# A change to a kernel

A Trainium2 kernel in raw Bass. Each change is traced through the code before it is run; then its result is given, and at the end why.

## The inputs

From the reference program:

~~~python
kernel_name = 'mk_decoder_preln_d1_seqx_r4_a8ff14'
~~~

The reference program's inputs, by name, type and shape:

~~~text
x: float32 [8, 512, 256]
ctx_1024: float32 [8, 512, 256]
L0_attn_Wqkv: float32 [256, 768]
L0_attn_bqkv: float32 [768]
L0_attn_Wln: float32 [256, 256]
L0_attn_bln: float32 [256]
L0_xattn_Wq: float32 [1024, 256]
L0_xattn_bq: float32 [1024]
L0_xattn_Wk: float32 [1024, 256]
L0_xattn_bk: float32 [1024]
L0_xattn_Wv: float32 [1024, 256]
L0_xattn_bv: float32 [1024]
L0_xattn_Wo: float32 [256, 1024]
L0_xattn_bo: float32 [256]
L0_ffn_router_w: float32 [256, 16]
L0_ffn_router_b: float32 [16]
L0_ffn_w1: float32 [16, 256, 512]
L0_ffn_b1: float32 [16, 512]
L0_ffn_w2: float32 [16, 512, 256]
L0_ffn_b2: float32 [16, 256]
~~~

## The kernel

This version passes the check below. Parts that the changes do not touch are left out, as marked.

~~~python
from contextlib import ExitStack
import numpy as np
import concourse.bass as bass
from concourse import mybir
F32 = mybir.dt.float32
F32R = mybir.dt.float32r
BF16 = mybir.dt.bfloat16
I32 = mybir.dt.int32
ACT = mybir.ActivationFunctionType
ALU = mybir.AluOpType
AX = mybir.AxisListType
P = 128
B, S, D = 8, 512, 256
N_TILES = S // P
KC = D // P
H, HD = 16, 64
INNER = H * HD
PAIRS = H // 2
E, TOPK, FF = 16, 4, 512
FC = FF // P
TOKENS = B * S
ALL_TILES = TOKENS // P
ROWS = 256
RT = ROWS // P
REGION = TOKENS + ROWS
MOE_TILES = (TOKENS * TOPK + E * (ROWS - 1)) // ROWS
SURE_BATCHES = B - 2
FULL_AT_LEAST = -(-(SURE_BATCHES * S * TOPK - E * (ROWS - 1)) // ROWS)
SURE_TILES = 24
assert SURE_TILES <= FULL_AT_LEAST
LATE_TILES = MOE_TILES - SURE_TILES
WE = KC * FF
ID, GATE = D, D + 1
PAY = D + 1 + E
PAD_STEP = PAY - D
GATE_AT = (0, 32, 64)
NY, NT = 3, 5
ADD_STEP = 16 * RT
ADDS_FROM = 16 * N_TILES * TOPK * ((B - 1) // NY)
LN_EPS, EPS_SUM, EPS_NORM = 1e-5, 1e-7, 1e-12
NEG = -1e30
class Signal:
    def __init__(self, nc, stack, name, events, step=1):
        self.sem = stack.enter_context(nc.semaphore(name))
        self.order = list(events)
        self.value = {event: (i + 1) * step for i, event in enumerate(self.order)}
        self.given, self.step = 0, step
    def go_on(self, events):
        self.value |= {event: (len(self.order) + i + 1) * self.step for i, event in enumerate(events)}
        self.order += events
        return self
    def of(self, event):
        assert self.order[self.given] == event, (self.sem, self.order[self.given], event)
        self.given += 1
        return self.sem
class Waits:
    def __init__(self, engine):
        self.engine, self.passed = engine, {}
    def wait_ge(self, signal, event, when=True):
        if when and self.passed.get(id(signal), 0) < signal.value[event]:
            self.engine.wait_ge(signal.sem, signal.value[event])
            self.passed[id(signal)] = signal.value[event]
class Phase:
    def __init__(self, nc, stack, sems, name):
        self.nc, self.stack, self.sems, self.name = nc, stack, sems, name
    def sb(self, name, shape, dtype=F32):
        return self.stack.enter_context(self.nc.sbuf_tensor(f"{self.name}_{name}", shape, dtype))
    def bank(self, name):
        return self.stack.enter_context(self.nc.psum_tensor(f"{self.name}_{name}", [P, 512], F32))
    def banks(self, name, n):
        return self.stack.enter_context(self.nc.psum_tensor(f"{self.name}_{name}", [P, n, 512], F32))
    def counts(self, name, events):
        return Signal(self.nc, self.sems, f"{self.name}_{name}", events)
    def landed(self, name, events):
        return Signal(self.nc, self.sems, f"{self.name}_{name}", events, 16)
class Ahead:
    def __init__(self, nc, stack, cT0, xT0):
        sb = lambda name, shape, dtype=F32: stack.enter_context(nc.sbuf_tensor(f"ahead_{name}", shape, dtype))
# ... lines 79 to 91 left out
class Kept:
    def __init__(self, nc, stack, ahead):
        sb = lambda name, shape, dtype=F32: stack.enter_context(nc.sbuf_tensor(f"kept_{name}", shape, dtype))
        self.xn3 = sb("xn3", [P, N_TILES, PAY])
        self.rows_i = [sb(f"rows{i}", [P, N_TILES, TOPK], I32) for i in range(2)]
        self.x_in = [sb(f"x{i}", [P, RT, PAY]) for i in range(2)]
        self.used, self.warm = sb("used", [P, E]), sb("warm", [P, 1])
        self.b1 = [sb(f"b1_{i}", [P, FC]) for i in range(2)]
        bits, wide = ahead.bits[:].rearrange("p a b -> p (a b)").bitcast(F32), RT * (PAY - D)
        self.b1T, self.scr = bits[:, 0:E * FC], bits[:, 2 * P:2 * P + 6 * E].rearrange("p (i e) -> p i e", e=E)
        self.tail = [bits[:, E * FC + i * wide:E * FC + (i + 1) * wide].rearrange("p (a c) -> p a c", a=RT) for i in range(NT)]
class Tables:
    def __init__(self, sb, scr):
        self.scr, self.scr_i, self.of_tile = scr, sb("scr_i", [P, E], I32), sb("of_tile", [P, 7])
    @staticmethod
    def of_part(part):
        return ["one", "up", "tiles_i", "tiles", *(("less",) if part else ()), "cum", "hit", "owner", "hit_tiles", "before",
                *(("some", "first", "behind", "here", "used", "owner_some") if part else ()), "row",
                *(("row_used",) if part else ()), ("meets", 1), ("meets", 2), *(("row_on",) if part else ()), "row_up", "row_at",
                *(("row_past", "row_some") if part else ("limit", "part_first", "part")),
                "owner_out", "row_out", ("landed", 1), ("landed", 2)]
    def count_tiles(self, dve, w, done, part, kept, count):
        one, tiles, cum = (self.scr[:, i, :] for i in range(3))
        mult, add, sub = ALU.mult, ALU.add, ALU.subtract
        dve.memset(one, 1.0).then_inc(done.of("one"), 1)
        dve.tensor_scalar(self.scr_i[:], count[:], float(part * (ROWS - 1)), None, add).then_inc(done.of("up"), 1)
        w.wait_ge(done, "up")
        dve.tensor_scalar(self.scr_i[:], self.scr_i[:], ROWS.bit_length() - 1, None, ALU.arith_shift_right
                          ).then_inc(done.of("tiles_i"), 1)
        w.wait_ge(done, "tiles_i")
# ... lines 122 to 127 left out
    def find_owners(self, dve, w, done, part, number, kept):
        one, tiles, cum, hit = (self.scr[:, i, :] for i in range(4))
        owner, before, row, some, meets_1, meets_2, used = (self.of_tile[:, i:i + 1] for i in range(7))
        mult, add, sub = ALU.mult, ALU.add, ALU.subtract
        w.wait_ge(done, "cum")
# ... lines 133 to 137 left out
        dve.tensor_reduce(before, tiles, AX.X, add).then_inc(done.of("before"), 1)
# ... lines 139 to 148 left out
    def find_rows(self, dve, w, done, part, number, kept, count):
        cum = self.scr[:, 2, :]
        owner, before, row, some, meets_1, meets_2, used = (self.of_tile[:, i:i + 1] for i in range(7))
        mult, add, sub = ALU.mult, ALU.add, ALU.subtract
        w.wait_ge(done, "owner_some" if part else "before")
        dve.tensor_tensor(row, number[:], before, op=sub).then_inc(done.of("row"), 1)
        w.wait_ge(done, "row")
        if part == 1:
            dve.tensor_tensor(row, row, some, op=mult).then_inc(done.of("row_used"), 1)
            w.wait_ge(done, "row_used")
        for back, meets in ((1, meets_1), (2, meets_2)):
            dve.tensor_scalar(meets, row, float(back - 1), float(ADD_STEP), ALU.is_le, mult).then_inc(done.of(("meets", back)), 1)
        w.wait_ge(done, ("meets", 2))
        if part == 1:
            dve.tensor_tensor(row, row, used, op=add).then_inc(done.of("row_on"), 1)
            w.wait_ge(done, "row_on")
        dve.tensor_scalar(row, row, float(ROWS), None, mult).then_inc(done.of("row_up"), 1)
        w.wait_ge(done, "row_up")
        dve.scalar_tensor_tensor(row, owner, float(REGION), row, op0=mult, op1=add).then_inc(done.of("row_at"), 1)
        w.wait_ge(done, "row_at")
        if part == 1:
            dve.tensor_tensor(row, row, count[:, 0:1], op=sub).then_inc(done.of("row_past"), 1)
            w.wait_ge(done, "row_past")
            dve.scalar_tensor_tensor(row, row, some, count[:, 0:1], op0=mult, op1=add).then_inc(done.of("row_some"), 1)
        else:
            dve.tensor_scalar(cum, cum, float(SURE_TILES), None, ALU.min).then_inc(done.of("limit"), 1)
# ... lines 175 to 177 left out
    def transpose(self, pe, w, done, bank, ident):
        w.wait_ge(done, done.order[-5])
        for i, column in enumerate((0, 2, 4, 5)):
            m = pe.transpose(bank[0:1, i * P:(i + 1) * P], self.of_tile[:, column:column + 1], ident[:])
        return m
    def give_out(self, dve, done, part, bank, ahead, routing):
        first, n = (0, SURE_TILES) if part == 0 else (SURE_TILES, LATE_TILES)
        dve.tensor_copy(routing["owner"][:, first:first + n], bank[0:1, 0:n]).then_inc(done.of("owner_out"), 1)
        dve.tensor_copy(routing["first_row"][:, first:first + n], bank[0:1, P:P + n]).then_inc(done.of("row_out"), 1)
        for back in (1, 2):
            skip = back if part == 0 else 0
            dve.tensor_tensor(routing["landed"][back - 1][:, first + skip:first + n], bank[0:1, (1 + back) * P + skip:(1 + back) * P + n],
                              ahead.landed_before[:, first + skip - back:first + n - back], op=ALU.add
                              ).then_inc(done.of(("landed", back)), 1)
def split3(a, b):
    (ah, al), (bh, bl) = a, b
    return ((al, bh), (ah, bl), (ah, bh))
def f32(ap):
    return ap.bitcast(F32)
def row_of(vector, n):
    return vector.rearrange("(a n) -> a n", a=1).broadcast_to([P, n])
def over_tiles(row, tiles):
    return row.rearrange("p (a c) -> p a c", a=1).broadcast_to([P, tiles, row.shape[1]])
def over_columns(ap, n):
    return ap.rearrange("p (t a) -> p t a", a=1).broadcast_to([P, ap.shape[1], n])
def first_attention(nc, sems, d, x1_dram, W, ahead, routing):
    with ExitStack() as stack:
# ... lines 205 to 234 left out
        T = [p.bank(f"T{i}") for i in range(2)]
        work = [p.bank(f"work{i}") for i in range(4)]
        KV, NB = p.bank("KV"), p.bank("NB")
# ... lines 238 to 322 left out
            def turn(key):
                i = turn_at[key]
                w.wait_ge(work_ev, turns[i - 4] if i >= 4 else None, i >= 4)
                return bank_of(key)
            def transpose_x(b):
                w.wait_ge(x_norm, b)
                for c in range(KC):
                    w.wait_ge(sqT_hi, (b - 2, c), b >= 2)
                    w.wait_ge(sqT_lo, (b - 2, c), b >= 2)
                    w.wait_ge(xT_lo, (b - 1, c), b == 1)
                    for t in range(N_TILES):
                        m = pe.transpose(T[c][:, t * P:(t + 1) * P], xn[:, t, c * P:(c + 1) * P], ident[:])
                    m.then_inc(xT_pe.of((b, c)), 1)
# ... lines 336 to 433 left out
            def transpose_x(b):
                w.wait_ge(work_pe, ("vv", b - 1, N_TILES - 1) if b >= 1 else None, b >= 1)
                for c in range(KC):
                    w.wait_ge(xT_pe, (b, c))
                    act.activation(xT[0][:, c, :], T[c][:], ACT.Copy).then_inc(xT_hi.of((b, c)), 1)
# ... lines 439 to 451 left out
            def split_v(b, u):
                ts = slice(2 * u, 2 * u + 2)
                w.wait_ge(work_ev, ("vv", b, 2 * u + 1))
                w.wait_ge(kv_pe, b - 2, b >= 2)
                act.activation(v[b % 2][0][:, ts, :], vv[:, ts, 0:D], ACT.Copy).then_inc(v_hi.of((b, u)), 1)
            def split_k(b, u):
                ts = slice(2 * u, 2 * u + 2)
                w.wait_ge(k2_ev, (b, u))
                w.wait_ge(kv_pe, b - 1, b >= 1)
                act.activation(k2s[0][:, ts, :], k2[:, ts, :], ACT.Copy).then_inc(k2_hi.of((b, u)), 1)
            def fourth(b, u):
                ts = slice(2 * u, 2 * u + 2)
                w.wait_ge(k2_ev, (b, u))
                w.wait_ge(nb_pe, b - 1, b >= 1)
                act.activation(k4[:, ts, :], k2[:, ts, :], ACT.Square).then_inc(k4_ev.of((b, u)), 1)
# ... lines 467 to 532 left out
            def find_mean(b):
                w.wait_ge(x_loaded[b % 3] if b < B else x1_back, b % B)
                w.wait_ge(x_norm, b - 1, b >= 1)
                for t in range(N_TILES):
                    i = dve.bn_stats(stats[:, t, :], x_of(b)[:, t, :])
                i.then_inc(x_stats.of(b), 1)
                w.wait_ge(x_stats, b)
                for t in range(N_TILES):
                    i = dve.bn_aggr(mv[:, t, :], stats[:, t, :])
                i.then_inc(x_mv.of(b), 1)
                w.wait_ge(x_mv, b)
                dve.tensor_scalar(rstd[:], mv[:, :, 1], LN_EPS, None, add).then_inc(x_var.of(b), 1)
            def normalise(b):
                w.wait_ge(x_rstd, b)
                w.wait_ge(xT_pe, (b - 1, KC - 1), b >= 1)
                for t in range(N_TILES):
                    i = dve.tensor_scalar(xn[:, t, :], x_of(b)[:, t, :], mv[:, t, 0:1], rstd[:, t:t + 1], sub, mult)
                i.then_inc(x_norm.of(b), 1)
            def transpose_x(b):
                w.wait_ge(work_pe, ("vv", b - 1, N_TILES - 1) if b >= 1 else None, b >= 1)
                for c in range(KC):
                    w.wait_ge(xT_hi, (b, c))
                    dve.tensor_tensor(xT[1][:, c, :], T[c][:], f32(xT[0][:, c, :]), op=sub).then_inc(xT_lo.of((b, c)), 1)
            def take_qk(b, t):
                w.wait_ge(b_mean_of, "centered")
                w.wait_ge(squared, (b - 1, t, "q4") if b >= 1 else None, b >= 1)
                w.wait_ge(work_pe, ("qk", b, t))
                dve.tensor_tensor(qk[:, t, :], bank_of(("qk", b, t))[:], bias[:, 0:512], op=add
                                  ).then_inc(work_ev.of(("qk", b, t)), 1)
            def take_vv(b, t):
                w.wait_ge(vl_bias, "sum")
                w.wait_ge(v_hi, (b - 1, t // 2), b >= 1)
                w.wait_ge(v_lo, (b - 1, t // 2), b >= 1)
                w.wait_ge(xb_ev, (b - 1, t // 2), b >= 1)
                w.wait_ge(work_pe, ("vv", b, t))
                dve.tensor_tensor(vv[:, t, :], bank_of(("vv", b, t))[:], bias[:, 512:1024], op=add
                                  ).then_inc(work_ev.of(("vv", b, t)), 1)
# ... lines 570 to 583 left out
            def split_k(b, u):
                ts = slice(2 * u, 2 * u + 2)
                w.wait_ge(kv_pe, b - 1, b >= 1)
                w.wait_ge(k2_hi, (b, u))
                dve.tensor_tensor(k2s[1][:, ts, :], k2[:, ts, :], f32(k2s[0][:, ts, :]), op=sub).then_inc(k2_lo.of((b, u)), 1)
            def weigh_q(b):
                r, aq = s4[b % 2], s2[b % 2][:, :, 0]
                w.wait_ge(s4_root, b)
                w.wait_ge(s2_inv, (b, 1))
                dve.tensor_tensor(r[:], r[:], aq, op=mult).then_inc(s4_a.of(b), 1)
                w.wait_ge(s4_a, b)
                dve.tensor_scalar(r[:], r[:], EPS_NORM, float(S) ** 0.5, ALU.max, mult).then_inc(s4_b.of(b), 1)
                w.wait_ge(s4_b, b)
                dve.reciprocal(r[:], r[:]).then_inc(s4_c.of(b), 1)
                w.wait_ge(s4_c, b)
                w.wait_ge(work_ev, ("y", b - 1, 1) if b >= 1 else None, b >= 1)
                dve.tensor_tensor(qf[:], r[:], aq, op=mult).then_inc(qf_ev.of(b), 1)
            def take_y(b, u):
                w.wait_ge(xb_ev, (b, u))
                w.wait_ge(qf_ev, b)
                w.wait_ge(x1_stored[b % 2], b - 2, b >= 2)
                w.wait_ge(work_pe, ("y", b, u))
                for t in (2 * u, 2 * u + 1):
                    i = dve.scalar_tensor_tensor(x1[b % 2][:, t, :], bank_of(("y", b, u))[:, (t % 2) * D:(t % 2 + 1) * D],
                                                 qf[:, t:t + 1], x_in[b % 3][:, t, :], op0=mult, op1=add)
                i.then_inc(work_ev.of(("y", b, u)), 1)
            def get_b2_ready():
                w.wait_ge(b2_in, len(GATE_AT) - 1)
                dve.tensor_copy(b2_hi[:], b2[:]).then_inc(b2_ready.of("cast"), 1)
                w.wait_ge(b2_ready, "cast")
                hi_rows, lo_rows = slice(0, GATE_AT[2]), slice(GATE_AT[2], P)
                dve.tensor_copy(ahead.b2s[hi_rows, :], b2[hi_rows]).then_inc(b2_ready.of("hi"), 1)
                dve.tensor_tensor(ahead.b2s[lo_rows, :], b2[lo_rows], f32(b2_hi[lo_rows]), op=sub).then_inc(b2_ready.of("lo"), 1)
            def repeat_halves():
                w.wait_ge(mask_set, "maskb")
                for odd in range(2):
                    for half_ in range(2):
                        mine, theirs = slice(HD * odd, HD * odd + HD), slice(HD * half_, HD * half_ + HD)
                        dve.tensor_copy(ahead.ident_of[mine, half_, :], identb[theirs])
                        i = dve.tensor_copy(ahead.mask_of[mine, half_, :], maskb[theirs])
                i.then_inc(halves_set.of(0), 1)
                w.wait_ge(small_in, "rb")
                dve.tensor_scalar(ahead.bqT[:], ahead.bqT[:], HD ** -0.5, None, mult).then_inc(bq_scaled.of(0), 1)
# ... lines 627 to 728 left out
        def gpsimd(pool):
            w = Waits(pool)
            def find_mean(b):
                w.wait_ge(x_var, b)
                pool.tensor_tensor(rstd[:], rstd[:], power[:], op=ALU.pow).then_inc(x_rstd.of(b), 1)
            def add_x(b, u):
                ts = slice(2 * u, 2 * u + 2)
                w.wait_ge(v_hi, (b, u))
                w.wait_ge(kv_pe, b - 2, b >= 2)
                pool.tensor_tensor(v[b % 2][1][:, ts, :], vv[:, ts, 0:D], f32(v[b % 2][0][:, ts, :]), op=ALU.subtract
                                   ).then_inc(v_lo.of((b, u)), 1)
                w.wait_ge(x_loaded[b % 3], b)
                w.wait_ge(x_norm, b)
                pool.tensor_tensor(x_in[b % 3][:, ts, :], vv[:, ts, D:512], x_in[b % 3][:, ts, :], op=ALU.add
                                   ).then_inc(xb_ev.of((b, u)), 1)
# ... lines 744 to 763 left out
            find_mean(1)
            for e_ in range(E):
                pool.memset(ahead.ebase[:, e_:e_ + 1], float(e_ * REGION + 1))
            pool.iota(ahead.number[:], [[0, 1]], base=0, channel_multiplier=1, allow_small_or_imprecise_dtypes=True)
            pool.iota(ahead.region[:], [[REGION, E]], base=0, channel_multiplier=0, allow_small_or_imprecise_dtypes=True)
# ... lines 769 to 793 left out
                    w.wait_ge(x_norm, B)
                    w.wait_ge(small_in, "rb")
                    pool.tensor_tensor(ahead.x1_0[:], ahead.x1_0[:], over_tiles(ahead.bo, N_TILES), op=ALU.add).then_inc(bo_added.of(0), 1)
                if b < B:
                    w.wait_ge(squared, (b, N_TILES - 1, "q4"))
                    pool.tensor_tensor(s4[b % 2][:], s4[b % 2][:], half[:], op=ALU.pow).then_inc(s4_root.of(b), 1)
                    add_x(b, 1)
        with nc.Block() as block:
            block.tensor(tensor)
            block.scalar(scalar)
            block.vector(vector)
            block.gpsimd(gpsimd)
            block.sync(sync)
        return x1_stored
BLOCKS = (3, 2, 1)
ROWS_OF = {3: (3,), 2: (2,), 1: (1, 0)}
PROB_AT = {3: 0, 2: 512, 1: 896, 0: 1152}
SCORE_COL = {3: 0, 2: 0, 1: 0, 0: 256}
MIN_COLS = 256
PROB_T_AT = {0: 0, 1: 512, 3: 896, 2: 1024}
TRIANGLE = 1280
TURNS = (((0, (0,)),), ((0, (1, 3)),), ((1, (0,)),), ((1, (1, 3)),), ((0, (2,)), (1, (2,))))
V_LATE = {2: 0, 3: 1, 4: 2, 5: 3}
V_EARLY = {0: 2, 1: 3}
V_NEXT = {5: 0, 7: 1}
LOAD_W2 = ((2, 4), (4, 8), (14, 16), (0, 2), (12, 14), (8, 10), (10, 12))
OF_LOAD = {e_: i for i, (first, last) in enumerate(LOAD_W2) for e_ in range(first, last)}
TURN_AT, LOW_BY_POOL = 14, (10, 13, 11)
CHAIN = {1: [("find3", B - 1)], 2: [("norm3", B - 1)], 3: [("transpose_x3", (B - 1, c)) for c in range(KC)], 4: [("route", B - 1)],
         5: [("choose", B - 1)], 6: [("mark", B - 1), ("weigh_gates", B - 1)], 7: [("place", B - 1)], 8: [("turn_gates", B - 1)],
         9: [("add_b2", (B - 1, 0))], 10: [("add_b2", (B - 1, 1))]}
ALONE = [at for steps in CHAIN.values() for at in steps if at[0] in ("transpose_x3", "route", "place", "turn_gates", "add_b2")]
ROUTE = ("logits", "top", "shift")
CHOOSE = ("sum", "inv", "prob", "top8")
MARK = ("guard", "marked", "mask", "mask16")
WEIGH = ("kept", "kept_sum", "kept_inv", "weight", "gate_hi", "gate_again", "gate_lo")
PLACE = ("pos", "count", "key", "key_masked", "key8")
ROUTING = {"route": ROUTE, "choose": CHOOSE, "mark": MARK, "weigh_gates": WEIGH, "place": PLACE}
SCATTERS, ALL_ROWS = 8, N_TILES * TOPK
SCATTER_AT = {7: ((0, 3), (1, 2), (2, 1)), 0: ((3, 3), (4, 2), (5, 1)), 1: ((6, 3), (7, 2))}
def attention_plan():
    plan = [("begin", None), ("project_k", 0), ("project_v", (0, 0)), ("project_q", 0), ("project_v", (0, 1))]
    high_w2, low_w2 = ((lambda *mine, step=step: [(step, e_) for e_ in mine]) for step in ("high_w2", "low_w2"))
    split_w2 = lambda *mine: high_w2(*mine) + low_w2(*mine)
    for n in range(B * PAIRS + 1):
        b, p = divmod(n, PAIRS)
        done, coming = b - 1, b + 1
        turns = [("turn", (n - 1, i)) for i in range(len(TURNS))] if n >= 1 else []
        finish = [("weigh", n - 1), ("keep", n - 1)] if n >= 1 else []
        sent = done if p == 7 else done - 1
        scatters = [("scatter", (sent, i, min(n, B * PAIRS - 1), blk)) for i, blk in SCATTER_AT.get(p, ())] if sent >= 0 else []
        if n == B * PAIRS:
            plan += [*turns, *split_w2(6, 7), *finish, *scatters]
            break
        gap, first, middle, second = [], [], [], []
# ... lines 849 to 867 left out
                       6: [("transpose_x", (coming, c)) for c in range(KC)]}.get(p, [])
            second += [("project_v", (2 * b + 2, V_NEXT[p]))] if p in V_NEXT else []
        else:
            second += {0: [("tables", 0)], 1: [("tables", 1)], 2: [("tables", 2), ("load_w2", 0)], 3: [("tables_turn", None)],
                       5: [*split_w2(2, 3), ("load_w2", 1), *((step, j) for j in range(2) for step in ("load_x", "load_w1"))],
                       6: [*split_w2(4, 5), *(("load_w2", i) for i in (2, 3))], 7: [*(("load_w2", i) for i in (4, 5, 6)), ("load_b1", None), *split_w2(14, 15)]}.get(p, [])
        start = [("project_v", (0, t)) for t in (2, 3)] if n == 0 else []
        plan += [("scores", (n, 3)), ("scores", (n, 2)), *start, *turns[0:2], ("soften", (n, 3)), *turns[2:4], ("soften", (n, 2))]
        plan += gap + [("even", (n, 3)), *turns[4:], ("even", (n, 2))]
        plan += [("project_k", n + 1)] if n + 1 < B * PAIRS else []
        plan += first
        plan += [("project_q", n + 1)] if n + 1 < B * PAIRS else []
        plan += [("scores", (n, 1)), ("soften", (n, 1)), *middle, ("even", (n, 1)), *second, *finish, *(split_w2(1) if n == B * PAIRS - 1 else []), *scatters]
    b, end = B - 1, B * PAIRS - 1
    plan += [("add_b2", (b - 1, 1)), ("store_x2", b - 1), ("split_w1", 0), ("turn_x", 0), ("load_x", 2), ("warm", None), *split_w2(10, 8, 13, 11),
             *(("scatter", (b - 1, i, end, 1)) for i, _ in SCATTER_AT[1]), ("output", (b, 1, 0)), ("output", (b, 1, 1)),
             ("load_w1", 2), ("split_w1", 1), ("load_w1", 3), *high_w2(0)]
    for j in range(MOE_TILES + 1):
        chain = CHAIN.get(j, [])
        steps = [("turn_x", j + 1), ("load_x", j + 3), ("turn_tables", None), *(high_w2(9, 12) + low_w2(0) if j == 0 else []),
                 ("hidden", j), *(low_w2(9, 12) if j == 0 else []), *chain[:1], ("split_w1", j + 2), ("load_w1", j + 4), ("results", j - 1), *chain[1:]]
        for step, at in steps:
            here = j == TURN_AT if step == "turn_tables" else (step, at) in chain or step[-3:] == "_w2" or 0 <= at < MOE_TILES
            plan += [(step, at)] if here else []
        plan += {8: [("count_tiles", None), ("pad_rows", None)], 10: [("find_owners", None)], 12: [("find_rows", None)],
                 11: [("store_x2", B - 1)], TURN_AT: [("give_tables", None)]}.get(j, [])
        plan += [("scatter_last", i) for i in (2 * (j - 8), 2 * (j - 8) + 1) if 0 <= i < ALL_ROWS]
        plan += [("pad", e_) for e_ in (2 * (j - 9), 2 * (j - 9) + 1) if 0 <= e_ < E]
    return plan
def cross_attention(nc, sems, spent, d, x1_dram, x1_stored, out, rows_dram, routing, W, projecting, ahead, kept, hold, plan):
    with ExitStack() as stack:
        p = Phase(nc, stack, sems, "xa")
        sb, signal, landed = p.sb, p.counts, p.landed
        upper = lambda name, shape: projecting.enter_context(nc.sbuf_tensor(f"xa_{name}", shape, F32R, side="right"))
        oT = tuple(sb(f"oT_{part}", [P, PAIRS // 2, S], F32R) for part in ("hi", "lo"))
        Wo = tuple(sb(f"Wo_{part}", [P, PAIRS, D], F32R) for part in ("hi", "lo"))
        cols = lambda n: sb(n, [P, N_TILES, D])
        ident, xn, ctx32, power = ahead.ident, ahead.xn, ahead.ctx32, ahead.power
        bqT, bkT, bvT, bo, rw, rb = ahead.bqT, ahead.bkT, ahead.bvT, ahead.bo, ahead.rw, ahead.rb
        ident_of, mask_of, tri, onesb = ahead.ident_of, ahead.mask_of, ahead.tri, ahead.onesb
        ebase, probs, sentinel, number = ahead.ebase, ahead.probs, ahead.sentinel, ahead.number
        region, landed_before, b2s = ahead.region, ahead.landed_before, ahead.b2s
        count = routing["count"]
        norm_of = lambda n: tuple(sb(f"ln{n}_{part}", shape) for part, shape in
                                  (("stats", [P, N_TILES, 6]), ("mv", [P, N_TILES, 2]), ("rstd", [P, N_TILES])))
        norms = {2: norm_of(2)}
        x1 = [ahead.x1_0, cols("x1_1")]
        xT = ahead.xT0
        cT = [ahead.cT0, tuple(upper(f"cT1{j}", [P, KC, S]) for j in range(2))]
        nmax = [sb(f"nmax{i}", [P, N_TILES, 2]) for i in range(2)]
        sums = [sb(f"sums{i}", [P, N_TILES, 2]) for i in range(2)]
        norms[3] = norm_of(3)
        xn3 = kept.xn3
        xn3T = xn[:].rearrange("p t c -> p (t c)").rearrange("p (k s) -> p k s", k=KC)
        small = lambda n, k=E: sb(n, [P, N_TILES, k])
# ... lines 923 to 932 left out
        own = lambda name, shape, dtype=F32: heads.enter_context(nc.sbuf_tensor(f"xa_{name}", shape, dtype))
# ... lines 934 to 946 left out
        SB = [p.banks(f"S{i}", 2) for i in range(2)]
# ... lines 948 to 956 left out
        turns = [(n, i) for n in pairs for i in range(len(TURNS))]
        v_tiles = [at for step, at in plan if step == "project_v"]
        gates_zero = signal("gates_zero", [0])
        Wo_in, Wo_hi, Wo_lo = landed("Wo_in", [0]), signal("Wo_hi", [0]), signal("Wo_lo", [0])
# ... lines 961 to 978 left out
        id_set = signal("id_set", batches)
        w2_in, w2_hi = [landed(f"w2_in{i}", [i]) for i in range(len(LOAD_W2))], signal("w2_hi", [at for step, at in plan if step == "high_w2"])
        low_w2, low_w2_pool = (signal(n, [at for step, at in plan if step == "low_w2" and (at in LOW_BY_POOL) == mine])
                               for n, mine in (("low_w2", False), ("low_w2_pool", True)))
        x3_pe, x3_ev = signal("x3_pe", blocks), signal("x3_ev", blocks)
        lg_pe, pos_pe, tables_pe = signal("lg_pe", batches), signal("pos_pe", batches), signal("tables_pe", [0])
        r_dve = signal("r_dve", [(at, n) for step, at in plan for n in ROUTING.get(step, ())])
        t_dve = signal("t_dve", Tables.of_part(0))
        b1_in = landed("b1_in", [0])
# ... lines 988 to 993 left out
        freed_by, alone_after, last_alone = [], {}, (s_exp, (B * PAIRS - 1, 1, 1))
        for step, at in plan:
            by = {"turn_gates": (gates_ev, at), "add_b2": (b2_ev, at), "transpose_x": (x_lo, at), "project_k": (k_lo, at), "project_q": (q_lo, at),
                  "project_v": (v_ev, at), "turn": (t_ev, at), "weigh": (o_lo, at), "output": (x2_ev, at),
# ... lines 998 to 1005 left out
        def bank(step, at):
            if (step, at) in alone_after:
                return SB[0][:, 1, :]
            return work[bank_of[step, at] % len(work)]
# ... lines 1010 to 1034 left out
        def tensor(pe, w, step, at):
            def work_bank(step, at):
                if (step, at) in alone_after:
                    w.wait_ge(*alone_after[step, at])
                    return bank(step, at)
                n = bank_of[step, at]
                if n >= len(work):
                    w.wait_ge(*freed_by[n - len(work)])
                return work[n % len(work)]
            if step == "transpose_x":
                b, c = at
                w.wait_ge(ln[2]["norm"], b)
                PJ = work_bank(step, at)
# ... lines 1048 to 1050 left out
            elif step in ("project_k", "project_q"):
# ... lines 1052 to 1061 left out
                PJ = work_bank(step, at)
# ... lines 1063 to 1067 left out
            elif step == "project_v":
# ... lines 1069 to 1072 left out
                PJ = work_bank(step, at)
# ... lines 1074 to 1102 left out
            elif step == "turn":
                n, turn = at
                w.wait_ge(s_norm, (n, 1))
                PJ = work_bank(step, at)
# ... lines 1107 to 1114 left out
            elif step == "weigh":
# ... lines 1116 to 1119 left out
                OB = work_bank(step, at)
# ... lines 1121 to 1128 left out
            elif step == "output":
# ... lines 1130 to 1135 left out
                PJ = work_bank(step, at)
# ... lines 1137 to 1142 left out
            elif step == "transpose_x3":
                b, c = at
                w.wait_ge(ln[3]["norm"], b)
                PJ = work_bank(step, at)
# ... lines 1147 to 1149 left out
            elif step == "route":
                b = at
                w.wait_ge(x3_ev, (b, KC - 1))
                PJ = work_bank(step, at)
# ... lines 1154 to 1158 left out
            elif step == "place":
                b = at
                w.wait_ge(r_dve, (b, "mask16"))
                PJ = work_bank(step, at)
# ... lines 1163 to 1169 left out
            elif step == "turn_gates":
                b = at
                w.wait_ge(r_dve, (b, "gate_lo"))
                PJ = work_bank(step, at)
# ... lines 1174 to 1176 left out
            elif step == "add_b2":
                b, u = at
                w.wait_ge(gates_ev, b)
                PJ = work_bank(step, at)
# ... lines 1181 to 1184 left out
            elif step == "tables_turn":
                PJ = work_bank(step, at)
# ... lines 1187 to 1281 left out
        def vector(dve, w, step, at):
            def stats_of(n, b, x):
                stats, mv, rstd = norms[n]
                w.wait_ge(ln[n]["norm"], b - 1, b - 1 in ln[n]["norm"].value)
                for t in range(N_TILES):
                    i = dve.bn_stats(stats[:, t, :], x[:, t, :])
                i.then_inc(ln[n]["stats"].of(b), 1)
                w.wait_ge(ln[n]["stats"], b)
                for t in range(N_TILES):
                    i = dve.bn_aggr(mv[:, t, :], stats[:, t, :])
                i.then_inc(ln[n]["mv"].of(b), 1)
                w.wait_ge(ln[n]["mv"], b)
                dve.tensor_scalar(rstd[:], mv[:, :, 1], LN_EPS, None, ALU.add).then_inc(ln[n]["var"].of(b), 1)
            def apply_norm(n, b, x, out):
                _, mv, rstd = norms[n]
                w.wait_ge(ln[n]["rstd"], b)
                for t in range(N_TILES):
                    i = dve.tensor_scalar(out[:, t, 0:D], x[:, t, :], mv[:, t, 0:1], rstd[:, t:t + 1], ALU.subtract,
                                          ALU.mult)
                i.then_inc(ln[n]["norm"].of(b), 1)
# ... lines 1302 to 1444 left out
            elif step == "place":
                b = at
                PJ = bank(step, at)
# ... lines 1448 to 1476 left out
        def gpsimd(pool, w, step, at):
# ... lines 1478 to 1505 left out
            elif step == "scatter":
                b, part, n, blk = at
                w.wait_ge(s_norm, (n, blk))
                for i in range(part * ALL_ROWS // SCATTERS, (part + 1) * ALL_ROWS // SCATTERS):
                    t, k = divmod(i, TOPK)
                    pool.indirect_dma_start(
                        rows_dram, bass.IndirectOffsetOnAxis(rows_i[b % 2][:, t, k:k + 1], 0), xn3[:, t, :], None
                    ).then_inc(scattered[of_batch(b)].of((b, t, k)), 16)
        engines = {"tensor": tensor, "scalar": scalar, "vector": vector, "gpsimd": gpsimd, "sync": sync}
# ... lines 1515 to 1517 left out
FEW, MORE, MORE_AT = 2, 4, 20
CHAIN_AT, CHAIN_END = 3, 12
LATE_ROOM = 536
def experts(nc, sems, d, rows_dram, out, routing, held, ahead, kept, gone):
    with ExitStack() as stack:
        p = Phase(nc, stack, sems, "ex")
        sb, signal, landed = p.sb, p.counts, p.landed
        W2_hi, W2_lo = held["w2_hi"], held["w2_lo"]
        ident, rows_i, xn3, pads = ahead.ident, kept.rows_i[(B - 1) % 2], kept.xn3, ahead.spare
        b1T, tail, sent = kept.b1T, kept.tail, gone["scattered"]
        as_w1 = lambda tile: tile[:].rearrange("p a b -> p (a b)").rearrange("p (k n) -> p k n", k=KC)
        two = lambda name, shape: tuple(sb(f"{name}{part}", shape, F32R) for part in range(2))
        xT_of, w1_of, h_of = (lambda i, name=name, shape=shape: two(f"{name}{i}", shape) for name, shape in
                              (("xT", [P, KC, ROWS]), ("w1_", [P, KC, FF]), ("hT", [P, FC, ROWS])))
        y_of = lambda i: sb(f"y{i}", [P, RT, D])
        xT1, w1_1 = xT_of(1), w1_of(1)
        h32, hT, y = sb("h32", [P, FC, ROWS]), [h_of(0), h_of(1)], [y_of(0), y_of(1)]
        b1 = kept.b1
        tables, pad_i = Tables(sb, kept.scr), sb("pad_i", [1, E], I32)
# ... lines 1537 to 1541 left out
        XB = [p.bank(f"X{i}") for i in range(2)]
        HB = [p.bank(f"H{i}") for i in range(4)]
        YB = [p.bank(f"Y{i}") for i in range(2)]
# ... lines 1545 to 1550 left out
        pad_set, pad_at = signal("pad_set", ["zero", "id"]), signal("pad_at", [0])
        padded = landed("padded", [(e_, a) for e_ in range(E) for a in range(RT)])
        t_dve, tables_pe = signal("t_dve", Tables.of_part(1)), signal("tables_pe", [0])
        scattered = landed("scattered", [(t, k) for t in range(N_TILES) for k in range(TOPK)])
# ... lines 1555 to 1558 left out
        w1_hi, w1_lo, b1_ev = (signal(n, tiles) for n in ("w1_hi", "w1_lo", "b1_ev"))
        w1_loaded = [landed(f"w1_loaded{i}", [j for j in tiles if buffer_of[j] == i]) for i in range(MORE)]
        h_pe, gelu, h_hi, h_lo = (signal(n, halves) for n in ("h_pe", "gelu", "h_hi", "h_lo"))
        y_pe, y_ev = signal("y_pe", tiles), signal("y_ev", tiles)
        bank_of = {j: 0 if CHAIN_AT <= j < CHAIN_END else j % 2 for j in tiles}
        x_bank = lambda j: XB[bank_of[j]]
        in_bank_before = {j: max((i for i in tiles[:j] if bank_of[i] == bank_of[j]), default=None) for j in tiles}
        end, last = B * PAIRS - 1, (N_TILES - 1, TOPK - 1)
        def sync(sp, w, step, j):
            if step == "load_x":
                w.wait_ge(gone["t_dve"], ("landed", 2))
                w.wait_ge(sent[gone["of_batch"](SURE_BATCHES - 1)], (SURE_BATCHES - 1, *last))
                w.wait_ge(sent[gone["of_batch"](B - 2)], (B - 2, *last), j >= SURE_TILES)
                w.wait_ge(scattered, last, j >= SURE_TILES or buffer_of[j] >= FEW)
                w.wait_ge(t_dve, ("landed", 2), j >= SURE_TILES)
                w.wait_ge(padded, (E - 1, RT - 1), j >= SURE_TILES)
                before = in_buffer_before[j]
                w.wait_ge(t_pe, before, before is not None)
                w.wait_ge(tail_set, before, before is not None)
                row = sp.value_load(row_i[0:1, j:j + 1], min_val=0, max_val=E * REGION - ROWS)
                sp.dma_start(x_in[buffer_of[j]][:], rows_dram[bass.ds(row, ROWS), :].rearrange("(p a) c -> p a c", p=P)
                             ).then_inc(x_loaded[buffer_of[j]].of(j), 16)
            elif step == "pad":
                w.wait_ge(pad_at, 0)
                w.wait_ge(pad_set, "id")
                row = sp.value_load(pad_i[0:1, j:j + 1], min_val=0, max_val=E * REGION - ROWS)
                for a in range(RT):
                    sp.dma_start(rows_dram[bass.ds(row, ROWS), :].rearrange("(p a) c -> p a c", p=P)[:, a, :],
                                 pads[:, a * PAD_STEP:a * PAD_STEP + PAY]).then_inc(padded.of((j, a)), 16)
            elif step == "load_w1":
                w.wait_ge(gone["t_dve"], ("landed", 2))
                w.wait_ge(gone["c_lo"], B - 1)
                w.wait_ge(gone["x2_ev"], (B - 2, 1, 1))
                w.wait_ge(t_dve, ("landed", 2), j >= SURE_TILES)
                before = in_buffer_before[j]
                w.wait_ge(w1_hi, before, before is not None)
                w.wait_ge(w1_lo, before, before is not None)
                w.wait_ge(gone["x2_out"], B - 1, j >= MORE_AT)
                own = sp.value_load(owner_i[0:1, j:j + 1], min_val=0, max_val=E - 1)
                sp.dma_start(w1_raw[buffer_of[j]], d['w1'][bass.ds(own, 1)].rearrange("a (k p) n -> p (a k) n", p=P)
                             ).then_inc(w1_loaded[buffer_of[j]].of(j), 16)
        def tensor(pe, w, step, j):
            if step == "turn_tables":
                w.wait_ge(x_hi, TURN_AT)
                w.wait_ge(x_lo, TURN_AT)
                tables.transpose(pe, w, t_dve, XB[0], ident).then_inc(tables_pe.of(0), 1)
            elif step == "turn_x":
                before = in_bank_before[j]
                w.wait_ge(x_loaded[buffer_of[j]], j)
                w.wait_ge(gone["s_exp"], (end, 1, 1))
                w.wait_ge(gone["b2_ev"], (B - 1, 1), j >= CHAIN_END)
                w.wait_ge(x_hi, before, before is not None)
                w.wait_ge(x_lo, before, before is not None)
                w.wait_ge(t_dve, ("landed", 2), j == TURN_AT + 2)
                for c in range(KC):
                    for a in range(RT):
                        m = pe.transpose(x_bank(j)[:, c * ROWS + a * P:c * ROWS + (a + 1) * P],
                                         x_in[buffer_of[j]][:, a, c * P:(c + 1) * P], ident[:])
                m.then_inc(t_pe.of(j), 1)
            elif step == "hidden":
# ... lines 1619 to 1626 left out
                for u in range(FC // 2):
                    bank = HB[2 * (j % 2) + u]
                    w.wait_ge(gelu, (j - 2, u), j >= 2)
                    for f in (2 * u, 2 * u + 1):
                        terms = [(ww, xx, c) for c in range(KC) for ww, xx in split3(w1[j % 2], xT[j % 2])]
                        for i, (ww, xx, c) in enumerate(terms):
                            m = pe.matmul(bank[:, (f % 2) * ROWS:(f % 2 + 1) * ROWS], ww[:, c, f * P:(f + 1) * P],
                                          xx[:, c, :], start=(i == 0), stop=(i == len(terms) - 1))
                    m.then_inc(h_pe.of((j, u)), 1)
            elif step == "results":
# ... lines 1637 to 1642 left out
                for a in range(RT):
                    terms = [(hh, W2, f) for f in range(FC) for hh, W2 in split3(hT[j % 2], (W2_hi, W2_lo))]
                    for i, (hh, W2, f) in enumerate(terms):
                        w.wait_ge(h_hi, (j, f // 2))
                        w.wait_ge(h_lo, (j, f // 2))
                        m = pe.matmul(bank[:, a * D:(a + 1) * D], hh[:, f, a * P:(a + 1) * P],
                                      W2[:, bass.ds(own * WE + f * D, D)],
                                      start=(i == 0), stop=(i == len(terms) - 1))
                m.then_inc(y_pe.of(j), 1)
        def scalar(act, w, step, j):
# ... lines 1653 to 1659 left out
            elif step == "hidden":
                w.wait_ge(b1_ev, j)
                for u in range(FC // 2):
# ... lines 1663 to 1665 left out
                    for f in (2 * u, 2 * u + 1):
                        i = act.activation(h32[:, f, :], HB[2 * (j % 2) + u][:, (f % 2) * ROWS:(f % 2 + 1) * ROWS],
                                           ACT.Gelu, bias=b1[j % 2][:, f:f + 1])
                    i.then_inc(gelu.of((j, u)), 1)
# ... lines 1670 to 1672 left out
            elif step == "results":
# ... lines 1674 to 1678 left out
                for a in range(RT):
                    i = act.activation(y[j % NY][:, a, :], YB[j % 2][:, a * D:(a + 1) * D], ACT.Copy,
                                       scale=tail[j % NT][:, a, bass.ds(own + GATE - D, 1)])
                i.then_inc(y_ev.of(j), 1)
        def vector(dve, w, step, j):
# ... lines 1684 to 1693 left out
            elif step == "split_w1":
# ... lines 1695 to 1705 left out
                own = dve.value_load(owner_i[0:1, j:j + 1], min_val=0, max_val=E - 1)
                dve.tensor_copy(b1[j % 2][:], b1T[:, bass.ds(own * FC, FC)]).then_inc(b1_ev.of(j), 1)
            elif step == "turn_x":
                w.wait_ge(x_loaded[buffer_of[j]], j)
                w.wait_ge(added[(j - NT) % NY], (j - NT, RT - 1), j >= NT)
                dve.tensor_copy(tail[j % NT], x_in[buffer_of[j]][:, :, D:PAY]).then_inc(tail_set.of(j), 1)
                w.wait_ge(x_hi, j)
                dve.tensor_tensor(xT[j % 2][1][:], x_bank(j)[:].rearrange("p (c s) -> p c s", c=KC),
# ... lines 1714 to 1720 left out
        def gpsimd(pool, w, step, j):
            if step == "scatter_last":
                t, k = divmod(j, TOPK)
                pool.indirect_dma_start(rows_dram, bass.IndirectOffsetOnAxis(rows_i[:, t, k:k + 1], 0), xn3[:, t, :], None
                                        ).then_inc(scattered.of((t, k)), 16)
            elif step == "pad_rows":
                pool.memset(pads[:], 0.0).then_inc(pad_set.of("zero"), 1)
                w.wait_ge(pad_set, "zero")
                for a in range(RT):
                    i = pool.iota(pads[:, ID + a * PAD_STEP:ID + a * PAD_STEP + 1].bitcast(I32), [[1, 1]], base=TOKENS + a,
                                  channel_multiplier=RT)
                i.then_inc(pad_set.of("id"), 1)
            elif step == "results":
# ... lines 1734 to 1745 left out
                for a in range(RT):
                    pool.indirect_dma_start(out, bass.IndirectOffsetOnAxis(tail[j % NT][:, a, 0:1].bitcast(I32), 0),
                                            y[j % NY][:, a, :], None, compute_op=ALU.add
                                            ).then_inc(added[j % NY].of((j, a)), 16)
# ... lines 1750 to 1753 left out
def routing_tiles(nc, stack):
    sb = lambda n, shape, dt=F32: stack.enter_context(nc.sbuf_tensor("routing_" + n, shape, dt))
    return {"count": sb("count", [P, E]), "owner": sb("owner", [1, MOE_TILES], I32),
            "landed": [sb(f"landed{i}", [1, MOE_TILES], I32) for i in range(2)],
            "first_row": sb("first_row", [1, MOE_TILES], I32)}
def decoder_layer(nc, d, out):
    with ExitStack() as stack:
        scratch = lambda n, shape: nc.dram_tensor(n, shape, F32, kind="Internal").ap()
        x1_dram = scratch("x1_rows", [B, P, N_TILES, D])
        rows_dram = scratch("expert_rows", [E * REGION, PAY])
        projecting = ExitStack()
        W = {name: tuple(projecting.enter_context(nc.sbuf_tensor(f"{name}_{part}", [P, KC, INNER], F32R, side="right"))
                         for part in ("hi", "lo")) for name in ("WkT", "WqT", "WvT")}
        cT0, xT0 = (tuple(projecting.enter_context(nc.sbuf_tensor(f"ahead_{name}_{part}", [P, KC, S], F32R, side="right"))
# ... lines 1768 to 1771 left out
        first = early.enter_context(nc.semaphore("first"))
        x1_stored = first_attention(nc, early, d, x1_dram, W, ahead, routing)
        spent = range(first.num, early.enter_context(nc.semaphore("spent")).num + 1)
        held = {}
        def hold(name):
            held[name] = stack.enter_context(nc.sbuf_tensor("experts_" + name, [P, E * WE], F32R, side="right"))
            return held[name]
        kept = Kept(nc, stack, ahead)
        plan = [*attention_plan(), ("finish", None)]
        attend, gone = cross_attention(nc, stack, spent, d, x1_dram, x1_stored, out, rows_dram, routing, W, projecting, ahead, kept,
                                       hold, plan)
        early.close()
        apply_experts = experts(nc, stack, d, rows_dram, out, routing, held, ahead, kept, gone)
        def tensor(pe):
            w = Waits(pe)
            for step, at in plan:
                attend["tensor"](pe, w, step, at)
                apply_experts["tensor"](pe, w, step, at)
        def scalar(act):
            w = Waits(act)
            for step, at in plan:
                attend["scalar"](act, w, step, at)
                apply_experts["scalar"](act, w, step, at)
        def vector(dve):
            w = Waits(dve)
            for step, at in plan:
                attend["vector"](dve, w, step, at)
                apply_experts["vector"](dve, w, step, at)
        def gpsimd(pool):
            w = Waits(pool)
            for step, at in plan:
                attend["gpsimd"](pool, w, step, at)
                apply_experts["gpsimd"](pool, w, step, at)
        def sync(sp):
            w = Waits(sp)
            for step, at in plan:
                attend["sync"](sp, w, step, at)
                apply_experts["sync"](sp, w, step, at)
# ... lines 1810 to 1815 left out
def kernel(**inputs):
# ... lines 1817 to 1829 left out
    for name, a in own.items():
        arrays["in_" + name] = np.ascontiguousarray(a)
        d[name] = nc.dram_tensor("in_" + name, a.shape, F32, kind="ExternalInput").ap()
    out = nc.dram_tensor("out", (TOKENS + ROWS, D), F32, kind="ExternalOutput").ap()
# ... lines 1834 to 1837 left out
~~~

## The check

Each version is built for the chip and then run in the instruction-level simulator with its race detector on. The run must end, and the outputs must be finite and agree with the reference within bounds. A version can fail by a data race, a semaphore race, a deadlock, NaN or inf, wrong values, a read of memory that it has not written, or a refusal by the build. The simulator fills memory that was never written with NaN and refuses most reads of bytes that still belong to an earlier tile. The race detector takes semaphore waits and drains, with what follows from them, as order. Queue order serves between TensorE's matmuls and transposes, except in the row-tile case below; on another engine it does not order a compute instruction's write after an earlier compute instruction's read, whatever the distance. It also counts as data races, when nothing orders them, two engines on one PSUM bank and 32-partition quadrant, reads included; two matmuls from different row tiles of one tiling mode into one bank and quadrant; and two Pool instructions in which different Q7 cores both read or both write the same 16 partitions, the cores being counted from each operand's start partition. A wait on an engine's compute instruction covers its earlier compute instructions. Most reads of SBUF or PSUM bytes last written under another tensor's name are refused, padding included.

## Change 1, to the kernel above

~~~diff
--- before.py
+++ after.py
@@ -1583,8 +1583,8 @@
                 w.wait_ge(pad_set, "id")
                 row = sp.value_load(pad_i[0:1, j:j + 1], min_val=0, max_val=E * REGION - ROWS)
                 for a in range(RT):
-                    sp.dma_start(rows_dram[bass.ds(row, ROWS), :].rearrange("(p a) c -> p a c", p=P)[:, a, :],
-                                 pads[:, a * PAD_STEP:a * PAD_STEP + PAY]).then_inc(padded.of((j, a)), 16)
+                    sp.dma_start(rows_dram[bass.ds(row, ROWS), :].rearrange("(p a) c -> p a c", p=P)[:, a, D:PAY],
+                                 pads[:, a * PAD_STEP + D:a * PAD_STEP + PAY]).then_inc(padded.of((j, a)), 16)
             elif step == "load_w1":
                 w.wait_ge(gone["t_dve"], ("landed", 2))
                 w.wait_ge(gone["c_lo"], B - 1)
~~~

### Trace

1. There is one hunk, in `sync`, step `"pad"`. The DRAM destination changes from `[:, a, :]` (PAY columns) to `[:, a, D:PAY]`. The source changes from `pads[:, a * PAD_STEP:a * PAD_STEP + PAY]` to `pads[:, a * PAD_STEP + D:a * PAD_STEP + PAY]`. The buffers are `rows_dram` and `pads`, and the semaphore is `padded`, whose events and step of 16 are unchanged.

2. Shapes. D = 256, E = 16, so PAY = 256 + 1 + 16 = 273 and PAD_STEP = 17. For a = 0 the source is `pads[:, 256:273]`, for a = 1 `pads[:, 273:290]`. Both are [128, 17]. The destination for each a is 128 rows of 17 contiguous floats, also [128, 17]. No dtype changes and the partition stays in dim 0 on the SBUF side. The descriptors are 68 bytes, which costs speed only: the Trainium skill says short transfers below 512 B are slow, not wrong. The operands are legal.

3. Is the source written before the read? `pool.memset(pads[:], 0.0)` writes it all, then the iotas write column `ID + a * PAD_STEP`, which is 256 and 273. These are the first columns of the two new slices. The DMA waits on `pad_set` "id", the later event, after `pad_set` "zero" was itself waited on by Pool. The source side closes.

4. Semaphore count. `padded` has 16 × 2 = 32 events at 16 each, last value 512. Each DMA still increments once per (j, a), and `load_x` still waits for `(E - 1, RT - 1)`, that is 512, when j >= 24. The order between pads and late loads is untouched.

5. Who now writes columns 0:256 of the padding rows? `rows_dram` is made by `scratch("expert_rows", [E * REGION, PAY])` with kind "Internal", so it has no input contents. The printed writers are the indirect scatters from `xn3[:, t, :]`, which write full 273-float rows at the token positions, and the pad DMAs. The pad row start comes from `pad_i`; its computation is among the lines left out, but the purpose visible in the code is that 256 rows past an expert's tokens get filler ids `TOKENS + a` and upward. Scatters have destinations per token and choice, 4096 × 4 = 16384 rows in all.

6. Are those columns read? `load_x` still copies `rows_dram[bass.ds(row, ROWS), :]` into the whole of `x_in`, all 273 columns. MOE_TILES = (16384 + 16 × 255) // 256 = 20464 // 256 = 79. The 79 tiles load 79 × 256 = 20224 rows, more than 16384, so at least 3840 row loads cannot be distinct token rows if tiles do not repeat.

7. Could the surplus tiles repeat real rows? In `find_rows`, part 1, `row` minus `count[:, 0:1]`, times `some`, plus `count[:, 0:1]` gives a tile with no owner the row `count[0]`, consistent with the rows after expert 0's tokens, which is padding. An owned last tile of an expert with a count not divisible by 256 also runs into padding. Both kinds read columns 0:256 of rows that only a pad DMA wrote. Early tiles, j < 24, take full tiles by the assertion on FULL_AT_LEAST, so they are unaffected.

8. Does anything skip those columns? `turn_x` on the tensor engine transposes `x_in[buffer_of[j]][:, a, c * P:(c + 1) * P]` for c = 0, 1, that is columns 0:256 of every row, padding included. The never-written DRAM holds NaN in the simulator, so, if the load itself goes through, NaN enters x_in and then the X bank, `xT`, and the matmuls of `hidden`.

9. Does the zero gate hide it? In `results`, `act.activation(y..., ACT.Copy, scale=tail...)` multiplies by the pad's gate, 0 from the memset. Zero times NaN is NaN, not 0. The add then goes to `out` at ids from TOKENS up, the spare 256 rows of the `(TOKENS + ROWS, D)` output. Those rows may be cut off in `kernel`, whose lines are left out. Even so NaN has passed through PE, ACT and the accumulating DMA on the way. If the transpose is computed as a product with the identity, the NaN also spreads to real tokens of the same partial tile.

10. Weighing. Shapes, semaphores and source bytes close. The certain fault is the feature part of padding rows, left unwritten and then loaded by late tiles on every schedule. Since unwritten DRAM is filled with NaN, the forecast is NaN turning up in the expert pipeline; a refusal of the unwritten read is the nearest alternative.

Verdict before the run: it produces NaN or inf (chance of passing: 6 in 100).

### Result

The version produced NaN or inf.

~~~text
NonfiniteError: expert_rows has 46848 nan elements, 67.03296703296702%
~~~

## Why change 1 failed

Another version passed the same check. Against the failing version:

~~~diff
--- before.py
+++ after.py
@@ -818,6 +818,7 @@
 V_NEXT = {5: 0, 7: 1}
 LOAD_W2 = ((2, 4), (4, 8), (14, 16), (0, 2), (12, 14), (8, 10), (10, 12))
 OF_LOAD = {e_: i for i, (first, last) in enumerate(LOAD_W2) for e_ in range(first, last)}
+PAD_AT = [*range(9, 17), *(j for j in range(17, 21) for _ in range(2))]
 TURN_AT, LOW_BY_POOL = 14, (10, 13, 11)
 CHAIN = {1: [("find3", B - 1)], 2: [("norm3", B - 1)], 3: [("transpose_x3", (B - 1, c)) for c in range(KC)], 4: [("route", B - 1)],
          5: [("choose", B - 1)], 6: [("mark", B - 1), ("weigh_gates", B - 1)], 7: [("place", B - 1)], 8: [("turn_gates", B - 1)],
@@ -892,7 +893,7 @@
         plan += {8: [("count_tiles", None), ("pad_rows", None)], 10: [("find_owners", None)], 12: [("find_rows", None)],
                  11: [("store_x2", B - 1)], TURN_AT: [("give_tables", None)]}.get(j, [])
         plan += [("scatter_last", i) for i in (2 * (j - 8), 2 * (j - 8) + 1) if 0 <= i < ALL_ROWS]
-        plan += [("pad", e_) for e_ in (2 * (j - 9), 2 * (j - 9) + 1) if 0 <= e_ < E]
+        plan += [("pad", e_) for e_ in range(E) if PAD_AT[e_] == j]
     return plan
 def cross_attention(nc, sems, spent, d, x1_dram, x1_stored, out, rows_dram, routing, W, projecting, ahead, kept, hold, plan):
     with ExitStack() as stack:
@@ -1583,8 +1584,8 @@
                 w.wait_ge(pad_set, "id")
                 row = sp.value_load(pad_i[0:1, j:j + 1], min_val=0, max_val=E * REGION - ROWS)
                 for a in range(RT):
-                    sp.dma_start(rows_dram[bass.ds(row, ROWS), :].rearrange("(p a) c -> p a c", p=P)[:, a, D:PAY],
-                                 pads[:, a * PAD_STEP + D:a * PAD_STEP + PAY]).then_inc(padded.of((j, a)), 16)
+                    sp.dma_start(rows_dram[bass.ds(row, ROWS), :].rearrange("(p a) c -> p a c", p=P)[:, a, :],
+                                 pads[:, a * PAD_STEP:a * PAD_STEP + PAY]).then_inc(padded.of((j, a)), 16)
             elif step == "load_w1":
                 w.wait_ge(gone["t_dve"], ("landed", 2))
                 w.wait_ge(gone["c_lo"], B - 1)
~~~

The cause is the narrowed copy `[:, a, D:PAY]` from `pads[:, a * PAD_STEP + D:a * PAD_STEP + PAY]`. It writes 17 floats of each padding row (id, gate columns) and leaves columns 0 to 255 of `rows_dram`, an `Internal` scratch tensor, unwritten. The check fills such memory with NaN. `load_x` still copies all 273 columns of 256 rows.

The message fits one such load: 256 × 273 = 69888 elements, and 46848 / 69888 = 67.03296703 %. Since 46848 = 183 × 256, the tile has 183 padding rows with every feature missing and 73 complete rows. It is likely an owned, partly filled late tile, because a tile wholly of padding would give 256 / 273. The message does not name the instruction; the load of `expert_rows` is the likely reader.

The third hunk restores `[:, a, :]` and the full PAY-wide source, so written, finite values cover the features, as in the passing kernel: zeros, except that in the a = 1 rows column 239 takes the a = 0 id from `pads` column 256. That cures the unwritten bytes; nothing is merely silenced.

The deciding rule is the check's: unwritten memory is NaN. On a chip (not run) the bytes would be whatever the scratch held. The padding results have zero gate and go to ids from TOKENS up, so harm depends on whether stale bits are non-finite and on how the transpose treats them, which the skill pages leave open.

The trace in hindsight. The forecast was right, and by the real cause. Steps 5 and 6 decided it: no writer for columns 0:256 of padding rows, and a load that still takes all 273. Their numbers recount: 79 tiles, 20224 rows, 3840 over.

Step 9, with the end of step 8 (NaN in the X bank, `xT` and the matmuls), is overtaken: "NaN has passed through PE, ACT and the accumulating DMA". The message reports NaN in `expert_rows` itself, so the path through later engines was not needed for the failure and is not shown. The doubt whether `kernel` cuts off the spare rows is thereby moot here. Steps 5 and 7 rested partly on left-out lines for `pad_i` and the owner; the 183 rows support the partial-tile reading. The spread through the transpose stays unsettled.

To carry over. When a padding write to scratch DRAM is narrowed to the columns that seem to matter, check the width of every later load of those rows: a zero gate does not make unwritten features readable.
